# A change to a kernel

A Trainium2 kernel in Tile for eight cores. Each change is traced through the code before it is run; then its result is given, and at the end why.

## The inputs

From the reference program:

~~~python
kernel_name = 'mk_seq_preln_d2_jaxref_r8_324883'
~~~

The reference program's inputs, by name, type and shape, before any split over the cores:

~~~text
L0_attn_x: bfloat16 [2, 1024, 256]
L0_attn_W_attn: bfloat16 [256, 768]
L0_attn_W_proj: bfloat16 [256, 256]
L0_attn_lambda_q1: bfloat16 [256]
L0_attn_lambda_k1: bfloat16 [256]
L0_attn_lambda_q2: bfloat16 [256]
L0_attn_lambda_k2: bfloat16 [256]
L0_ffn_W_syn: bfloat16 [1024, 256]
L0_ffn_b_syn: bfloat16 [1024]
L0_ffn_W_out: bfloat16 [256, 1024]
L0_ffn_b_out: bfloat16 [256]
L0_ffn_gamma: bfloat16 [256]
L0_ffn_beta: bfloat16 [256]
L1_attn_Wq: bfloat16 [256, 2048]
L1_attn_Wk: bfloat16 [256, 2048]
L1_attn_Wv: bfloat16 [256, 2048]
L1_attn_Wo: bfloat16 [2048, 256]
L1_attn_bo: bfloat16 [256]
L1_ffn_w1: bfloat16 [256, 256]
L1_ffn_w3: bfloat16 [256, 256]
L1_ffn_w2: bfloat16 [256, 256]
L1_ffn_wr: bfloat16 [8, 256]
~~~

## The kernel

This version passes the check below. Lines that stand in the diff are not repeated here, as marked.

~~~python
# ... lines 1 to 3 stand in the diff
from concourse import mybir
BF = mybir.dt.bfloat16
F32 = mybir.dt.float32
ALU = mybir.AluOpType
ACT = mybir.ActivationFunctionType
AX = mybir.AxisListType
LAM_INIT = 0.2
EPS = 1e-5
NIT = 16
GROUP = [list(range(8))]
def input_shard_spec():
    return {"L0_attn_x": ("core_a", None, None)}
def _consts():
    ident = np.eye(128, dtype=np.float32)
    sel = np.zeros((2, 2, 2, 128, 128), np.float32)
    for p in range(2):
# ... lines 20 to 27 stand in the diff
                    sel[0, p, 0, qr, e + 48] = 1
# ... lines 29 to 44 stand in the diff
    for n in range(NIT + 1):
        f[:, 131 + n] = 2.0 ** -(n + 1)
    bm = np.zeros((8, 128, 2), np.float32)
    for r in range(8):
        bm[r, :, r // 4] = 1.0 - LAM_INIT
    return bfc, f, bm
def kernel(tc, ins, outs):
    nc = tc.nc
    out = outs[0]
    x = ins["L0_attn_x"]
    bfc_np, fc_np, bm_np = _consts()
    bfc_d = nc.inline_tensor(bfc_np, name="bfc")
# ... lines 57 to 64 stand in the diff
            tc.psum_pool(name="ps", bufs=2) as ps:
        def ps_s(dt=F32, w=1024):
            return ps.tile([128, w], dt, name="s", tag="s", bufs=2)
        def ps_t(dt=F32, w=512):
            return ps.tile([128, w], dt, name="t", tag="t", bufs=2)
        def ps_o(dt=F32, w=512):
# ... lines 71 to 269 stand in the diff
                ms = slice(p * 128, (p + 1) * 128)
# ... lines 271 to 325 stand in the diff
            cc.wait_inc(rs, inc, acquire=[recv[:]])
        tsT = sb.tile([128, 2, 1024], BF, name="tsT", tag="D4")
        toT = sb.tile([128, 8, 256], BF, name="toT")
        for k in range(2):
            tp = ps_t(BF, 1024)
            for t in range(8):
                PE.transpose(tp[:, t * 128:(t + 1) * 128], tsyn[:, t * 256 + k * 128:t * 256 + (k + 1) * 128], ident)
            S.copy(tsT[:, k, :], tp[:])
        for q in range(2):
            tp = ps_t(BF, 1024)
            for n in range(4):
                for t in range(2):
                    c = 4 * q + n
                    PE.transpose(tp[:, (n * 2 + t) * 128:(n * 2 + t + 1) * 128],
                                 tout[:, t * 1024 + c * 128:t * 1024 + (c + 1) * 128], ident)
            V.tensor_copy(toT[:, 4 * q:4 * q + 4, :].rearrange("p a b -> p (a b)"), tp[:])
        w132T = sb.tile([128, 3, 2, 256], BF, name="w132T")
        for i in range(3):
            tp = ps_t(BF, 1024)
            for k in range(2):
# ... lines 346 to 352 stand in the diff
            PE.transpose(tp[:, k * 8:(k + 1) * 8], wr[:, k * 128:(k + 1) * 128], ident[0:8, 0:8])
        S.copy(wrT[:].rearrange("p a b -> p (a b)"), tp[:, 0:16])
        vaug2 = sb.tile([128, 2, 16, 130], BF, name="vaug2", tag="W8")
        G.memset(vaug2[:, :, :, 64:65], 1.0)
        G.memset(vaug2[:, :, :, 129:130], 1.0)
        kvbd = sb.tile([128, 16, 130], BF, name="kvbd")
        G.memset(kvbd[:], 0.0)
        def ln(dst, src, dst2=None):
            s6 = wk.tile([128, 6], F32, name="s6")
            V.bn_stats(s6[:], src)
            m2 = wk.tile([128, 2], F32, name="m2")
            V.bn_aggr(m2[:], s6[:])
            r = wk.tile([128, 1], F32, name="r")
            S.activation(r[:], m2[:, 1:2], ACT.Ln, bias=epst[:])
            S.activation(r[:], r[:], ACT.Exp, scale=-0.5)
            for d in (dst, dst2):
                if d is not None:
                    V.tensor_scalar(d, src, m2[:, 0:1], r[:], ALU.subtract, ALU.mult)
        def transp(dst, src):
            tp = ps_t(BF, 1024)
            for k in range(2):
                for t in range(2):
                    PE.transpose(tp[:, (k * 2 + t) * 128:(k * 2 + t + 1) * 128], src[:, t, k * 128:(k + 1) * 128],
                                 ident)
            V.tensor_copy(dst[:].rearrange("p a b -> p (a b)"), tp[:, 0:512])
# ... lines 378 to 387 stand in the diff
        transp(xfT, xfb)
        z = sb.tile([128, 2, 1024], F32, name="z", tag="A8")
        tcur, stab = [], []
        for t in range(2):
            zp = ps_s()
            for h in range(2):
                for k in range(2):
                    PE.matmul(zp[:, h * 512:(h + 1) * 512], xfT[:, k, t * 128:(t + 1) * 128],
                              tsT[:, k, h * 512:(h + 1) * 512], start=k == 0, stop=k == 1)
            V.scalar_tensor_tensor(z[:, t, :], zp[:], sca[:, 0:1], bsyn[:], ALU.mult, ALU.add)
            zm = wk.tile([128, 1], F32, name="zm", tag="zm")
            V.tensor_reduce(zm[:], z[:, t, :], AX.X, ALU.max)
            V.tensor_scalar(zm[:], zm[:], 0.0, None, ALU.max)
            sta = sb.tile([128, NIT + 1], F32, name=f"stab{t}")
            V.tensor_scalar(sta[:], fc[:, 131:131 + NIT + 1], zm[:], None, ALU.mult)
            tc_ = sb.tile([128, 1], F32, name=f"tcur{t}")
            V.tensor_copy(tc_[:], sta[:, 0:1])
            tcur.append(tc_)
            stab.append(sta)
        nt1 = sb.tile([128, 1], F32, name="nt1")
        jv = sb.tile([128, 1024], BF, name="jv", tag="Q2a")
        js = sb.tile([128, 1024], BF, name="js", tag="Q2b")
        for n in range(NIT):
            cn = wk.tile([128, 2], F32, name="cn")
            V.tensor_scalar(nt1[:], tcur[1][:], -1.0, None, ALU.mult)
            S.activation(js[:], z[:, 1, :], ACT.Sign, bias=nt1[:], accum_out=cn[:, 1:2])
            V.tensor_scalar(jv[:], z[:, 0, :], tcur[0][:], None, ALU.is_ge, ALU.add, accum_out=cn[:, 0:1])
            for t in range(2):
                d = wk.tile([128, 1], F32, name=f"d{t}")
                V.tensor_scalar(d[:], cn[:, t:t + 1], 101.5 if t == 0 else -820.5, 0.5, ALU.is_ge, ALU.subtract)
                V.scalar_tensor_tensor(tcur[t][:], d[:], stab[t][:, n:n + 1], tcur[t][:], ALU.mult, ALU.add)
        hid = sb.tile([128, 2, 1024], BF, name="hid", tag="B4")
        hT = sb.tile([128, 8, 256], BF, name="hT", tag="C4")
        for t in range(2):
            V.tensor_tensor(tcur[t][:], tcur[t][:], stab[t][:, NIT:NIT + 1], ALU.subtract)
            V.tensor_scalar(tcur[t][:], tcur[t][:], 0.0, None, ALU.max)
            V.scalar_tensor_tensor(hid[:, t, :], z[:, t, :], tcur[t][:], z[:, t, :], ALU.is_ge, ALU.mult)
            tp = ps_t(BF, 1024)
            for n in range(8):
                PE.transpose(tp[:, n * 128:(n + 1) * 128], hid[:, t, n * 128:(n + 1) * 128], ident)
            S.copy(hT[:, :, t * 128:(t + 1) * 128], tp[:].rearrange("p (n q) -> p n q", n=8))
        x2 = sb.tile([128, 2, 256], F32, name="x2")
        hb = sb.tile([128, 2, 256], BF, name="hb")
        for t in range(2):
            yp = ps_o()
            for n in range(8):
                PE.matmul(yp[:, 0:256], hT[:, n, t * 128:(t + 1) * 128], toT[:, n, :], start=n == 0, stop=n == 7)
            y = wk.tile([128, 256], F32, name="y")
            G.tensor_tensor(xf[:, t, :], xf[:, t, :], vecs[:, 0, :], ALU.add)
            V.scalar_tensor_tensor(y[:], yp[:, 0:256], sca[:, 1:2], xf[:, t, :], ALU.mult, ALU.add)
            yn = wk.tile([128, 256], F32, name="yn")
            ln(yn[:], y[:])
            V.tensor_tensor(yn[:], yn[:], vecs[:, 1, :], ALU.mult)
            G.tensor_tensor(x1[:, t, :], x1[:, t, :], vecs[:, 2, :], ALU.add)
            V.tensor_tensor(x2[:, t, :], yn[:], x1[:, t, :], ALU.add)
            ln(hb[:, t, :], x2[:, t, :])
        hbT = sb.tile([128, 2, 256], BF, name="hbT")
        transp(hbT, hb)
        kn = sb.tile([128, 2, 2048], BF, name="kn", tag="T8")
        for t in range(2):
            for i in range(2):
                for c in range(2):
                    pp = ps_s()
                    for h in range(2):
                        cs = c * 1024 + h * 512
                        for k in range(2):
                            PE.matmul(pp[:, h * 512:(h + 1) * 512], hbT[:, k, t * 128:(t + 1) * 128],
                                      wqkv[:, i, k, cs:cs + 512], start=k == 0, stop=k == 1)
                    if i == 0:
                        V.tensor_scalar(kn[:, t, c * 1024:(c + 1) * 1024], pp[:], 0.0, None, ALU.max)
                    else:
                        dst = vaug2[:, t, c * 8:(c + 1) * 8, :].rearrange("p a (b d) -> p a b d", b=2)[:, :, :, 0:64]
                        S.copy(dst, pp[:].rearrange("p (a b d) -> p a b d", a=8, b=2))
        kvs = sb.tile([128, 16, 65], BF, name="kvs")
        def six(pt):
            return pt[:].rearrange("p (b c) -> p b c", b=2)[:, :, 0:390].rearrange("p b (q e) -> p b q e", q=3)
        for g in range(3):
            n = min(6, 16 - 6 * g)
            pp = ps_s()
            for i in range(n):
                base = (i // 3) * 512 + (i % 3) * 130
                hp = 6 * g + i
                for t in range(2):
                    PE.matmul(pp[:, base:base + 130], kn[:, t, hp * 128:(hp + 1) * 128], vaug2[:, t, hp, :],
                              start=t == 0, stop=t == 1)
            for hf, eng in ((0, V.tensor_copy), (1, S.copy)):
                prt = slice(64 * hf, 64 * hf + 64)
                if n == 6:
                    eng(kvs[prt, 6 * g:6 * g + 6, :].rearrange("p (b q) e -> p b q e", b=2),
                        six(pp)[prt, :, :, 65 * hf:65 * hf + 65])
                else:
                    eng(kvs[prt, 6 * g:6 * g + 3, :], six(pp)[prt, 0, :, 65 * hf:65 * hf + 65])
                    eng(kvs[prt, 6 * g + 3:6 * g + 4, :], six(pp)[prt, 1, 0:1, 65 * hf:65 * hf + 65])
        kvall = sb.tile([128, 8, 16 * 65], BF, name="kvall", tag="ex")
        with tc.collective(replica_groups=GROUP, shared_outs=[kvall[:]], sems=1) as cc:
            (rs,) = cc.sems
            inc = cc.remote_dma_broadcast_einops(kvall[:], kvs[:].rearrange("p a b -> p (a b)"), remote_sem=rs,
                                                 repeat="R p f -> S p R f")
            cc.wait_inc(rs, inc, acquire=[kvall[:]])
        qT = sb.tile([128, 16, 256], BF, name="qT")
        for g in range(4):
            pp = ps_s()
            for i in range(4):
                f = g * 4 + i
                for k in range(2):
                    PE.matmul(pp[:, i * 256:(i + 1) * 256], wqkv[:, 2, k, f * 128:(f + 1) * 128], hbT[:, k, :],
                              start=k == 0, stop=k == 1)
            V.tensor_scalar(qT[:, g * 4:(g + 1) * 4, :].rearrange("p a b -> p (a b)"), pp[:], 0.0, None, ALU.max)
        k01 = sb.tile([128, 2, 16 * 65], BF, name="k01", tag="E4")
        V.tensor_tensor(k01[:], kvall[:, bass.ds(b4_v, 2), :], kvall[:, bass.ds(b4_v + 2, 2), :], ALU.add)
        k01v = k01[:].rearrange("p c (a e) -> p c a e", a=16)
        for hf in range(2):
            prt = slice(64 * hf, 64 * hf + 64)
            V.tensor_tensor(kvbd[prt, :, 64 * hf:64 * hf + 64], k01v[prt, 0, :, 0:64], k01v[prt, 1, :, 0:64], ALU.add)
            V.tensor_tensor(kvbd[prt, :, 128 + hf:129 + hf], k01v[prt, 0, :, 64:65], k01v[prt, 1, :, 64:65], ALU.add)
        on = sb.tile([128, 2, 16, 2, 64], BF, name="on", tag="A8")
        oT = sb.tile([128, 16, 256], BF, name="oT")
        for t in range(2):
            for g in range(3):
                n = min(6, 16 - 6 * g)
                pp = ps_s()
                for i in range(n):
                    base = (i // 3) * 512 + (i % 3) * 130
                    hp = 6 * g + i
                    PE.matmul(pp[:, base:base + 130], qT[:, hp, t * 128:(t + 1) * 128], kvbd[:, hp, :],
                              start=True, stop=True)
                v6 = six(pp)
                for b in range(2):
                    m = min(3, n - 3 * b)
                    a0 = 6 * g + 3 * b
                    nr = wk.tile([128, 3, 2], F32, name="nr", tag="nr", bufs=3)
                    V.tensor_scalar(nr[:, 0:m, :], v6[:, b, 0:m, 128:130], 1e-6, None, ALU.max)
                    V.reciprocal(nr[:, 0:m, :], nr[:, 0:m, :])
                    V.tensor_tensor(on[:, t, a0:a0 + m, :, :],
                                    v6[:, b, 0:m, 0:128].rearrange("p q (h e) -> p q h e", h=2),
                                    nr[:, 0:m, :].unsqueeze(3).to_broadcast([128, m, 2, 64]), ALU.mult)
            for g in range(2):
                tp = ps_t(BF, 1024)
                for i in range(8):
                    PE.transpose(tp[:, i * 128:(i + 1) * 128],
                                 on[:, t, g * 8 + i].rearrange("p h e -> p (h e)"), ident)
                S.copy(oT[:, g * 8:(g + 1) * 8, t * 128:(t + 1) * 128], tp[:].rearrange("p (n q) -> p n q", n=8))
        x3 = sb.tile([128, 2, 256], F32, name="x3")
        x3b = sb.tile([128, 2, 256], BF, name="x3b")
        h3 = sb.tile([128, 2, 256], BF, name="h3")
        for t in range(2):
            pp = ps_o()
            for n in range(16):
                PE.matmul(pp[:, 0:256], oT[:, n, t * 128:(t + 1) * 128], wo[:, n, :], start=n == 0, stop=n == 15)
            G.tensor_tensor(x2[:, t, :], x2[:, t, :], vecs[:, 3, :], ALU.add)
# ... lines 538 to 543 stand in the diff
            inc = cc.remote_dma_broadcast_einops(xall[:], x3b[:].rearrange("p a b -> p (a b)"), remote_sem=rs,
                                                 repeat="R p f -> S p R f")
            cc.wait_inc(rs, inc, acquire=[xall[:]])
        of = out.rearrange("a b c -> (a b) c")
# ... lines 548 to 571 stand in the diff
            for k in range(2):
                PE.matmul(lg[:, t * 8:(t + 1) * 8], h3T[:, k, t * 128:(t + 1) * 128], wrT[:, k, :],
                          start=k == 0, stop=k == 1)
        ls = wk.tile([128, 2, 8], F32, name="ls")
        V.tensor_copy(ls[:].rearrange("p a b -> p (a b)"), lg[:, 0:16])
        for t in range(2):
            m8 = wk.tile([128, 8], F32, name="m8")
            V.max(m8[:], ls[:, t, :])
            nm = wk.tile([128, 1], F32, name="nm")
            V.tensor_scalar(nm[:], m8[:, 0:1], -1.0, None, ALU.mult)
            ge = wk.tile([128, 8], F32, name="ge")
            S.activation(ge[:], ls[:, t, :], ACT.Exp, bias=nm[:])
            gs = wk.tile([128, 1], F32, name="gs")
            V.scalar_tensor_tensor(ge[:], ls[:, t, :], m8[:, 1:2], ge[:], ALU.is_ge, ALU.mult, accum_out=gs[:])
            V.reciprocal(gs[:], gs[:])
            V.tensor_scalar(gt[:, t, :], ge[:], gs[:], None, ALU.mult)
        h2 = sb.tile([128, 2, 256], BF, name="h2")
        pp = ps_t()
        for t in range(2):
# ... lines 591 to 597 stand in the diff
                PE.matmul(yp[:, i * 8:(i + 1) * 8], h2[:, t, i * 128:(i + 1) * 128], gt[:, t, :],
                          start=t == 0, stop=t == 1)
        ysb = sb.tile([128, 16], F32, name="ysb")
        V.tensor_copy(ysb[:], yp[:, 0:16])
        yall = sb.tile([128, 8, 16], F32, name="yall")
        with tc.collective(replica_groups=GROUP, shared_outs=[yall[:]], sems=1) as cc:
            (rs,) = cc.sems
            inc = cc.remote_dma_broadcast_einops(yall[:], ysb[:], remote_sem=rs, repeat="R p f -> S p R f")
            cc.wait_inc(rs, inc, acquire=[yall[:]])
        yt = sb.tile([128, 16], F32, name="yt")
        V.tensor_reduce(yt[:], yall[:].rearrange("p r f -> p f r"), AX.X, ALU.add)
        ytb = sb.tile([128, 16], BF, name="ytb")
        V.tensor_copy(ytb[:], yt[:])
        fp = ps_o()
        for k in range(2):
            PE.matmul(fp[0:8, 0:256], ytb[:, k * 8:(k + 1) * 8], w132T[:, 2, k, :], start=k == 0, stop=k == 1)
        fo = sb.tile([8, 256], BF, name="fo")
        V.tensor_tensor(fo[:], fp[0:8, 0:256], x3[0:8, 0, :], ALU.add)
        nc.sync.dma_start(out=of[0:8, :], in_=fo[:])
~~~

## The check

Each version is built for the chip and then run in the instruction-level simulator with its race detector on. The run must end, and the outputs must be finite and agree with the reference within bounds. A version can fail by a data race, a semaphore race, a deadlock, NaN or inf, wrong values, a read of memory that it has not written, or a refusal by the build. The simulator fills memory that was never written with NaN and refuses most reads of bytes that still belong to an earlier tile. Tile gives a tile its slot at its first write; tiles of one tag take their slots in the order in which the code first writes them, while other ready work may be reordered; a deadlock over slots is found when the kernel is built.

## Change 1, to the kernel above

~~~diff
--- before.py
+++ after.py
@@ -1,3 +1,4 @@
+import ml_dtypes
 import numpy as np
 import concourse.bass as bass
 import concourse.tile as tile
@@ -20,8 +21,8 @@
         for a in range(2):
             for g in range(2):
                 for d in range(8):
-                    qr = g * 32 + (2 * p + a) * 8 + d
-                    kr = 64 + qr
+                    qr = g * 64 + (2 * p + a) * 8 + d
+                    kr = 32 + qr
                     e = 64 * a + g * 8 + d
                     sel[0, p, 0, qr, e] = 1
                     sel[0, p, 1, qr, e + 16] = 1
@@ -29,16 +30,14 @@
                     sel[1, p, 0, kr, e] = 1
                     sel[1, p, 0, kr, e + 16] = 1
                     sel[1, p, 1, kr, e + 48] = 1
-    bsel = np.zeros((128, 128), np.float32)
-    for h in range(4):
-        bsel[32 * h + 16, 32 * h:32 * h + 32] = 1
-    mats = [ident] + [sel[q, p, l] for q in range(2) for p in range(2) for l in range(2)] + [bsel]
-    bfc = np.concatenate(mats, axis=1)
+    mats = [ident] + [sel[q, p, l] for q in range(2) for p in range(2) for l in range(2)]
+    bfc = np.concatenate(mats, axis=1).astype(ml_dtypes.bfloat16)
     sc = 8 ** -0.5
     f = np.zeros((128, 3 + 128 + NIT + 1), np.float32)
     f[0:32, 0] = sc
-    f[64:128, 0] = 1.0
-    f[32:64, 1] = -sc
+    f[32:64, 0] = 1.0
+    f[96:128, 0] = 1.0
+    f[64:96, 1] = -sc
     for r in (32, 33, 96, 97):
         f[r, 2] = 1.0
     f[:, 3:131] = ident
@@ -57,8 +56,6 @@
     fc_d = nc.inline_tensor(fc_np, name="fcc")
     bm_d = nc.inline_tensor(bm_np, name="bmask")
     PE, V, S, G = nc.tensor, nc.vector, nc.scalar, nc.gpsimd
-    pid_s = nc.sync.partition_id()
-    j_s = nc.sync.snap(pid_s % 4)
     pid_v = nc.vector.partition_id()
     b4_v = nc.vector.snap((pid_v // 4) * 4)
     with tc.sbuf_pool(name="sb", bufs=1) as sb, tc.sbuf_pool(name="wk", bufs=2) as wk, \
@@ -71,199 +68,220 @@
             return ps.tile([128, w], dt, name="o", tag="o", bufs=1)
         def ps_m(dt=F32, w=512):
             return ps.tile([128, w], dt, name="m", tag="m", bufs=1)
+        ET = mybir.EngineType
+        man = tc.manual_schedule(engines={ET.PE, ET.Activation, ET.DVE, ET.Pool, ET.SP})
+        man.__enter__()
+        S.preload_act_table_set("natural_log_exp_and_others")
         xb = sb.tile([128, 8, 256], BF, name="xb")
         for h in range(2):
             nc.sync.dma_start(out=xb[:, 4 * h:4 * h + 4, :],
                               in_=x[0, 512 * h:512 * h + 512, :].rearrange("(t p) e -> p t e", p=128))
+        cb = sb.tile([128, bfc_np.shape[1]], BF, name="cb")
+        nc.scalar.dma_start(out=cb[:], in_=bfc_d[:])
+        fc = sb.tile([128, fc_np.shape[1]], F32, name="fc")
+        nc.scalar.dma_start(out=fc[:], in_=fc_d[:])
+        lamv = sb.tile([128, 4, 2], BF, name="lamv")
+        for i, n in enumerate(("q1", "k1", "q2", "k2")):
+            G.dma_start(out=lamv[:, i, :], in_=ins["L0_attn_lambda_" + n].rearrange("(p c) -> p c", c=2))
+        pid_s = nc.sync.partition_id()
+        j_s = nc.sync.snap(pid_s % 4)
         wst = sb.tile([128, 2, 192], BF, name="wst")
         wa = ins["L0_attn_W_attn"].rearrange("(k p) n -> p k n", p=128)
-        for i, base in enumerate((0, 256, 128, 384)):
-            nc.sync.dma_start(out=wst[:, :, 32 * i:32 * i + 32], in_=wa[:, :, bass.ds(j_s * 32 + base, 32)])
+        for k in range(2):
+            nc.sync.dma_start(out=wst[:, k, 0:128].rearrange("p (g c) -> p g c", g=4),
+                              in_=wa[:, k, 0:512].rearrange("p (g c) -> p g c", g=4)[:, :, bass.ds(j_s * 32, 32)])
         nc.sync.dma_start(out=wst[:, :, 128:192], in_=wa[:, :, bass.ds(j_s * 64 + 512, 64)])
-        cb = sb.tile([128, bfc_np.shape[1]], BF, name="cb")
-        G.dma_start(out=cb[:], in_=bfc_d[:])
-        fc = sb.tile([128, fc_np.shape[1]], F32, name="fc")
-        nc.scalar.dma_start(out=fc[:], in_=fc_d[:])
-        bm = sb.tile([128, 2], F32, name="bm")
-        nc.sync.dma_start(out=bm[:], in_=bm_d[bass.ds(pid_s, 1)].rearrange("o p c -> (o p) c"))
-        lamv = sb.tile([128, 4, 2], BF, name="lamv")
-        for i, n in enumerate(("q1", "k1", "q2", "k2")):
-            nc.scalar.dma_start(out=lamv[:, i, :], in_=ins["L0_attn_lambda_" + n].rearrange("(p c) -> p c", c=2))
-        xo = sb.tile([128, 2, 256], BF, name="xo")
-        nc.sync.dma_start(out=xo[:], in_=x[0, bass.ds(j_s * 256, 256), :].rearrange("(t p) e -> p t e", p=128))
-        ident = cb[:, 0:128]
-        def sel(q, p, l):
-            o = 128 * (1 + q * 4 + p * 2 + l)
-            return cb[:, o:o + 128]
-        bsel = cb[:, 128 * 9:128 * 10]
-        identf = fc[:, 3:131]
         wsw = sb.tile([128, 4096], BF, name="wsw", tag="W8")
         wsyn = wsw[:, 0:2048].rearrange("p (t d) -> p t d", t=8)
         wout = wsw[:, 2048:4096].rearrange("p (t d) -> p t d", t=2)
-        nc.scalar.dma_start(out=wsyn, in_=ins["L0_ffn_W_syn"].rearrange("(t p) d -> p t d", p=128))
-        nc.scalar.dma_start(out=wout, in_=ins["L0_ffn_W_out"].rearrange("(t p) d -> p t d", p=128))
-        wpp = sb.tile([128, 4, 256], BF, name="wpp")
-        G.memset(wpp[:], 0.0)
-        for hh in range(4):
-            nc.scalar.dma_start(out=wpp[32 * hh:32 * hh + 16, :, :],
-                                in_=ins["L0_attn_W_proj"].rearrange("(j h d) n -> h d j n", j=4, h=4)[hh])
+        nc.sync.dma_start(out=wsyn, in_=ins["L0_ffn_W_syn"].rearrange("(t p) d -> p t d", p=128))
+        nc.sync.dma_start(out=wout, in_=ins["L0_ffn_W_out"].rearrange("(t p) d -> p t d", p=128))
+        bm = sb.tile([128, 2], F32, name="bm")
+        nc.sync.dma_start(out=bm[:], in_=bm_d[bass.ds(pid_s, 1)].rearrange("o p c -> (o p) c"))
+        xo = sb.tile([128, 2, 256], BF, name="xo")
+        nc.sync.dma_start(out=xo[:], in_=x[0, bass.ds(j_s * 256, 256), :].rearrange("(t p) e -> p t e", p=128))
+        wpj = sb.tile([128, 2, 256], BF, name="wpj")
+        nc.sync.dma_start(out=wpj[:], in_=ins["L0_attn_W_proj"].rearrange("(k p) n -> p k n", p=128))
         bsyn = sb.tile([128, 1024], BF, name="bsyn")
-        nc.scalar.dma_start(out=bsyn[:], in_=ins["L0_ffn_b_syn"][:].partition_broadcast(128))
+        nc.sync.dma_start(out=bsyn[:], in_=ins["L0_ffn_b_syn"][:].partition_broadcast(128))
+        w132 = sb.tile([128, 3, 2, 256], BF, name="w132")
+        for i, n in enumerate(("w1", "w3", "w2")):
+            nc.sync.dma_start(out=w132[:, i], in_=ins["L1_ffn_" + n].rearrange("(t p) d -> p t d", p=128))
+        wr = sb.tile([8, 256], BF, name="wr")
+        nc.sync.dma_start(out=wr[:], in_=ins["L1_ffn_wr"][:])
         vecs = sb.tile([128, 4, 256], BF, name="vecs")
         for i, n in enumerate(("L0_ffn_b_out", "L0_ffn_gamma", "L0_ffn_beta", "L1_attn_bo")):
-            nc.scalar.dma_start(out=vecs[:, i, :], in_=ins[n][:].partition_broadcast(128))
+            nc.sync.dma_start(out=vecs[:, i, :], in_=ins[n][:].partition_broadcast(128))
         wqkv = sb.tile([128, 3, 2, 2048], BF, name="wqkv")
         for i, n in enumerate(("Wk", "Wv", "Wq")):
             nc.sync.dma_start(out=wqkv[:, i], in_=ins["L1_attn_" + n].rearrange("(k p) n -> p k n", p=128))
         wo = sb.tile([128, 16, 256], BF, name="wo")
         nc.sync.dma_start(out=wo[:], in_=ins["L1_attn_Wo"].rearrange("(k p) n -> p k n", p=128))
-        w132 = sb.tile([128, 3, 2, 256], BF, name="w132")
-        for i, n in enumerate(("w1", "w3", "w2")):
-            nc.scalar.dma_start(out=w132[:, i], in_=ins["L1_ffn_" + n].rearrange("(t p) d -> p t d", p=128))
-        wr = sb.tile([8, 256], BF, name="wr")
-        nc.scalar.dma_start(out=wr[:], in_=ins["L1_ffn_wr"][:])
+        ident = cb[:, 0:128]
+        def sel(q, p, l):
+            o = 128 * (1 + q * 4 + p * 2 + l)
+            return cb[:, o:o + 128]
+        identf = fc[:, 3:131]
         onesm = sb.tile([128, 128], BF, name="onesm")
         V.memset(onesm[:], 1.0 / 256)
         onesf = sb.tile([128, 128], F32, name="onesf")
         V.memset(onesf[:], 1.0)
         epst = sb.tile([128, 1], F32, name="epst")
         V.memset(epst[:], EPS)
-        zt = []
+        zt, qbz = [], []
         for i in range(2):
             z_ = sb.tile([128, 2, 2, 64], BF, name=f"ztile{i}")
             G.memset(z_[:], 0.0)
             zt.append(z_)
-        vaug = sb.tile([128, 8, 4, 32], BF, name="vaug")
-        G.memset(vaug[:], 0.0)
+            b_ = sb.tile([128, 2, 2, 128], BF, name=f"qbz{i}")
+            G.memset(b_[:], 0.0)
+            qbz.append(b_)
+        vaug = sb.tile([128, 8, 4, 17], BF, name="vaug")
         G.memset(vaug[:, :, :, 16:17], 1.0)
+        xT = sb.tile([128, 2, 1024], BF, name="xT", tag="E4")
+        st = sb.tile([128, 8, 6], F32, name="st")
+        mv = sb.tile([128, 8, 2], F32, name="mv")
+        r8 = sb.tile([128, 8], F32, name="r8")
+        for hf in range(2):
+            tp = ps_t(BF, 1024)
+            for t in range(4):
+                for k in range(2):
+                    PE.transpose(tp[:, (k * 4 + t) * 128:(k * 4 + t + 1) * 128],
+                                 xb[:, 4 * hf + t, k * 128:(k + 1) * 128], ident)
+            for t in range(4):
+                V.bn_stats(st[:, 4 * hf + t, :], xb[:, 4 * hf + t, :])
+            S.copy(xT[:, :, hf * 512:(hf + 1) * 512], tp[:].rearrange("p (k q) -> p k q", k=2))
+            for t in range(4):
+                V.bn_aggr(mv[:, 4 * hf + t, :], st[:, 4 * hf + t, :])
+        S.activation(r8[:], mv[:, :, 1], ACT.Ln, bias=epst[:])
+        S.activation(r8[:], r8[:], ACT.Exp, scale=-0.5)
         lp = wk.tile([128, 2, 2], F32, name="lp")
         V.tensor_tensor(lp[:], lamv[:, 0:4:2, :], lamv[:, 1:4:2, :], ALU.mult)
         lr = wk.tile([128, 2], F32, name="lr")
         V.tensor_reduce(lr[:], lp[:], AX.X, ALU.add)
-        lps = ps_m()
+        mps = ps_m()
+        for k in range(2):
+            PE.matmul(mps[:, 0:192], onesm[:], wst[:, k, :], start=k == 0, stop=k == 1)
+        wc = sb.tile([128, 2, 192], F32, name="wc")
+        whi = sb.tile([128, 2, 192], BF, name="whi")
+        wlo = sb.tile([128, 2, 192], BF, name="wlo")
+        V.tensor_tensor(wc[:], wst[:], mps[:, 0:192].unsqueeze(1).to_broadcast([128, 2, 192]), ALU.subtract)
+        V.tensor_copy(whi[:], wc[:])
+        V.tensor_tensor(wlo[:], wc[:], whi[:], ALU.subtract)
+        qk = ps_s()
+        for n, (w, k) in enumerate(((whi, 0), (whi, 1), (wlo, 0), (wlo, 1))):
+            PE.matmul(qk[:, 0:512], w[:, k, 0:128], xT[:, k, 0:512], start=n == 0, stop=n == 3)
+        lps = ps_o()
         PE.matmul(lps[:, 0:2], onesf[:], lr[:], start=True, stop=True)
+        rbp = ps_s()
+        for t in range(8):
+            PE.matmul(rbp[:, t * 128:(t + 1) * 128], r8[:, t:t + 1].to_broadcast([128, 128]), identf,
+                      start=True, stop=True)
+        for n, (w, k) in enumerate(((whi, 0), (whi, 1), (wlo, 0), (wlo, 1))):
+            PE.matmul(qk[:, 512:1024], w[:, k, 0:128], xT[:, k, 512:1024], start=n == 0, stop=n == 3)
         le = wk.tile([128, 2], F32, name="le")
         S.activation(le[:], lps[:, 0:2], ACT.Exp)
         lam = wk.tile([128, 1], F32, name="lam")
         V.scalar_tensor_tensor(lam[:], le[:, 0:1], LAM_INIT, le[:, 1:2], ALU.add, ALU.subtract)
         svec = sb.tile([128, 1], F32, name="svec")
         V.scalar_tensor_tensor(svec[:], fc[:, 1:2], lam[:], fc[:, 0:1], ALU.mult, ALU.add)
-        mps = ps_m()
-        for k in range(2):
-            PE.matmul(mps[:, 0:192], onesm[:], wst[:, k, :], start=k == 0, stop=k == 1)
-        wc = sb.tile([128, 2, 192], F32, name="wc")
-        whi = sb.tile([128, 2, 192], BF, name="whi")
-        wlo = sb.tile([128, 2, 192], BF, name="wlo")
-        for k in range(2):
-            V.tensor_tensor(wc[:, k, :], wst[:, k, :], mps[:, 0:192], ALU.subtract)
-        V.tensor_copy(whi[:], wc[:])
-        V.tensor_tensor(wlo[:], wc[:], whi[:], ALU.subtract)
-        xT = sb.tile([128, 2, 1024], BF, name="xT", tag="E4")
-        st = sb.tile([128, 8, 6], F32, name="st")
-        mv = sb.tile([128, 8, 2], F32, name="mv")
-        for k in range(2):
-            tp = ps_t(BF, 1024)
-            for t in range(8):
-                PE.transpose(tp[:, t * 128:(t + 1) * 128], xb[:, t, k * 128:(k + 1) * 128], ident)
-            if k == 0:
-                S.copy(xT[:, k, :], tp[:])
-            else:
-                V.tensor_copy(xT[:, k, :], tp[:])
-        for t in range(8):
-            V.bn_stats(st[:, t, :], xb[:, t, :])
-            V.bn_aggr(mv[:, t, :], st[:, t, :])
-        r8 = sb.tile([128, 8], F32, name="r8")
-        S.activation(r8[:], mv[:, :, 1], ACT.Ln, bias=epst[:])
-        S.activation(r8[:], r8[:], ACT.Exp, scale=-0.5)
-        rbp = ps_s()
-        for t in range(8):
-            PE.matmul(rbp[:, t * 128:(t + 1) * 128], r8[:, t:t + 1].to_broadcast([128, 128]), identf,
-                      start=True, stop=True)
         rb = sb.tile([128, 1024], F32, name="rb", tag="B4")
-        S.copy(rb[:], rbp[:])
-        qk = ps_s()
-        for h in range(2):
-            n = 0
-            for w in (whi, wlo):
-                for k in range(2):
-                    PE.matmul(qk[:, h * 512:(h + 1) * 512], w[:, k, 0:128], xT[:, k, h * 512:(h + 1) * 512],
-                              start=n == 0, stop=n == 3)
-                    n += 1
         qkf = sb.tile([128, 1024], F32, name="qkf", tag="C4")
         qhi = sb.tile([128, 1024], BF, name="qhi", tag="Q2a")
         qlo = sb.tile([128, 1024], BF, name="qlo", tag="Q2b")
         for h in range(2):
             hs = slice(h * 512, (h + 1) * 512)
-            V.scalar_tensor_tensor(qkf[:, hs], qk[:, hs], svec[:], rb[:, hs], ALU.mult, ALU.mult)
+            S.activation(rb[:, hs], rbp[:, hs], ACT.Copy, scale=svec[:])
+        for h in range(2):
+            hs = slice(h * 512, (h + 1) * 512)
+            V.tensor_tensor(qkf[:, hs], qk[:, hs], rb[:, hs], ALU.mult)
             S.copy(qhi[:, hs], qkf[:, hs])
             V.tensor_tensor(qlo[:, hs], qkf[:, hs], qhi[:, hs], ALU.subtract)
-        qa, ka = [], []
-        for p in range(2):
-            q_ = sb.tile([128, 1024], BF, name=f"qa{p}")
-            k_ = sb.tile([128, 1024], BF, name=f"ka{p}")
-            for which, dst in ((1, k_), (0, q_)):
-                e = ps_s()
-                for h in range(2):
-                    hs = slice(h * 512, (h + 1) * 512)
-                    PE.matmul(e[:, hs], sel(which, p, 0), qhi[:, hs], start=True, stop=False)
-                    PE.matmul(e[:, hs], sel(which, p, 1), qlo[:, hs], start=False, stop=True)
-                if which == 1:
-                    S.activation(dst[:], e[:], ACT.Identity, bias=fc[:, 2:3])
+        qa = [sb.tile([128, 1024], BF, name=f"qa{p}") for p in range(2)]
+        ka = [sb.tile([128, 1024], BF, name=f"ka{p}") for p in range(2)]
+        def expand(which, p, hv, hs_):
+            dst = (qa, ka)[which][p]
+            e = ps_s()
+            for h in hs_:
+                hs = slice(h * 512, (h + 1) * 512)
+                PE.matmul(e[:, hs], sel(which, p, 0), qhi[:, hs], start=True, stop=False)
+                PE.matmul(e[:, hs], sel(which, p, 1), qlo[:, hs], start=False, stop=True)
+            hs = slice(hs_[0] * 512, (hs_[-1] + 1) * 512)
+            if which == 1:
+                if hv:
+                    V.tensor_scalar(dst[:, hs], e[:, hs], fc[:, 2:3], None, ALU.add)
                 else:
-                    S.copy(dst[:], e[:])
-            qa.append(q_)
-            ka.append(k_)
+                    S.activation(dst[:, hs], e[:, hs], ACT.Identity, bias=fc[:, 2:3])
+            elif hv:
+                V.tensor_copy(dst[:, hs], e[:, hs])
+            else:
+                S.copy(dst[:, hs], e[:, hs])
+        expand(0, 0, 0, (0,))
+        expand(1, 0, 1, (0,))
+        expand(1, 0, 0, (1,))
+        expand(0, 1, 1, (0,))
+        expand(1, 1, 0, (0, 1))
+        expand(0, 0, 1, (1,))
+        expand(0, 1, 0, (1,))
         vps = ps_t()
         for t in range(8):
             for k in range(2):
                 PE.matmul(vps[:, t * 64:(t + 1) * 64], xT[:, k, t * 128:(t + 1) * 128], whi[:, k, 128:192],
                           start=k == 0, stop=k == 1)
-        for t in range(8):
-            V.tensor_scalar(vaug[:, t, :, 0:16], vps[:, t * 64:(t + 1) * 64].rearrange("p (h d) -> p h d", h=4),
-                            r8[:, t:t + 1], None, ALU.mult)
+        V.tensor_tensor(vaug[:, :, :, 0:16], vps[:].rearrange("p (t h d) -> p t h d", t=8, h=4),
+                        r8[:].unsqueeze(2).unsqueeze(3).to_broadcast([128, 8, 4, 16]), ALU.mult)
         absum = sb.tile([128, 2], F32, name="absum")
         junk = sb.tile([128, 2048], BF, name="junk", tag="D4")
-        S.activation(junk[:], wsw[:, 0:2048], ACT.Abs, accum_out=absum[:, 0:1])
-        S.activation(junk[:], wsw[:, 2048:4096], ACT.Abs, accum_out=absum[:, 1:2])
-        aps = ps_m()
-        PE.matmul(aps[:, 0:2], onesf[:], absum[:], start=True, stop=True)
         sca = sb.tile([128, 2], F32, name="sca")
-        V.tensor_scalar(sca[:], aps[:, 0:2], 1.0 / (1024 * 256), None, ALU.mult)
         thr = sb.tile([128, 2], F32, name="thr")
-        V.tensor_scalar(thr[:], sca[:], 1e-8, 0.5, ALU.add, ALU.mult)
         nthr = sb.tile([128, 2], F32, name="nthr")
-        V.tensor_scalar(nthr[:], thr[:], -1.0, None, ALU.mult)
         tern = sb.tile([128, 4096], BF, name="tern", tag="T8")
         tsyn = tern[:, 0:2048]
         tout = tern[:, 2048:4096]
-        ta = sb.tile([128, 512], BF, name="ta")
-        tb = sb.tile([128, 512], BF, name="tb")
-        def ternary_chunk(i):
-            w, dst, c = ((wsw[:, 0:2048], tsyn, 0), (wsw[:, 2048:4096], tout, 1))[i // 4]
-            sl = slice((i % 4) * 512, (i % 4 + 1) * 512)
-            src = w[:, sl]
-            G.tensor_scalar(ta[:], src, thr[:, c:c + 1], None, ALU.is_gt)
-            G.tensor_scalar(tb[:], src, nthr[:, c:c + 1], None, ALU.is_lt)
-            G.tensor_tensor(dst[:, sl], ta[:], tb[:], ALU.subtract)
-        send = sb.tile([128, 8, 256], BF, name="send")
-        recv = sb.tile([128, 8, 256], BF, name="recv")
-        mxs = {}
-        def s_pair(u, p):
-            if p == 0:
-                mxs[u] = wk.tile([128, 4], F32, name="mx", tag="mx", bufs=3)
-            tl = [ps_s(), ps_s()]
-            for h in range(2):
-                for a in range(2):
-                    PE.matmul(tl[a][:, h * 512:(h + 1) * 512], qa[p][64 * a:64 * a + 64, u * 128:(u + 1) * 128],
-                              ka[p][64 * a:64 * a + 64, h * 512:(h + 1) * 512], start=True, stop=True)
+        ta = sb.tile([128, 256], BF, name="ta")
+        tb = sb.tile([128, 256], BF, name="tb")
+        def scales():
+            S.activation(junk[:], wsw[:, 0:2048], ACT.Abs, accum_out=absum[:, 0:1])
+            S.activation(junk[:], wsw[:, 2048:4096], ACT.Abs, accum_out=absum[:, 1:2])
+            aps = ps_o()
+            PE.matmul(aps[:, 0:2], onesf[:], absum[:], start=True, stop=True)
+            asb = wk.tile([128, 2], F32, name="asb")
+            S.copy(asb[:], aps[:, 0:2])
+            G.tensor_scalar(sca[:], asb[:], 1.0 / (1024 * 256), None, ALU.mult)
+            G.tensor_scalar(thr[:], sca[:], 1e-8, 0.5, ALU.add, ALU.mult)
+            G.tensor_scalar(nthr[:], thr[:], -1.0, None, ALU.mult)
+        def ternary_op(i):
+            i, o = i // 3, i % 3
+            c = i // 8
+            sl = slice(i * 256, (i + 1) * 256)
+            src = wsw[:, sl]
+            if o == 0:
+                G.tensor_scalar(ta[:], src, thr[:, c:c + 1], None, ALU.is_gt)
+            elif o == 1:
+                G.tensor_scalar(tb[:], src, nthr[:, c:c + 1], None, ALU.is_lt)
+            else:
+                G.tensor_tensor(tern[:, sl], ta[:], tb[:], ALU.subtract)
+        send = sb.tile([128, 8, 128], BF, name="send")
+        recv = sb.tile([128, 8, 128], BF, name="recv")
+        mxs, ops, pts = {}, {}, {}
+        def s_tile(n):
+            u, p, h = n // 4, (n // 2) % 2, n % 2
+            if n % 4 == 0:
+                mxs[u] = wk.tile([128, 2, 2, 2], F32, name="mx", tag="mx", bufs=3)
+            tl = ps_s()
             for a in range(2):
-                V.tensor_reduce(mxs[u][:, 2 * p + a:2 * p + a + 1], tl[a][:], AX.X, ALU.max, negate=True)
-        qbs = {}
-        def max_rows(u):
+                PE.matmul(tl[:, a * 512:(a + 1) * 512], qa[p][64 * a:64 * a + 64, u * 128:(u + 1) * 128],
+                          ka[p][64 * a:64 * a + 64, h * 512:(h + 1) * 512], start=True, stop=True)
+            V.tensor_reduce(mxs[u][:, p, :, h], tl[:].rearrange("p (a k) -> p a k", a=2), AX.X, ALU.max, negate=True)
+        def z_ops(u):
             z_ = zt[u % 2]
-            mx = mxs[u][:].rearrange("p (a b) -> p a b", a=2)
-            G.tensor_copy(z_[:, :, :, 32], mx)
-            G.tensor_tensor(z_[:, :, :, 33], mx, z_[:, :, :, 32], ALU.subtract)
+            mx = mxs[u]
+            mm = wk.tile([128, 2, 2], F32, name="mm", tag="mm")
+            G.tensor_tensor(mm[:], mx[:, :, :, 0], mx[:, :, :, 1], ALU.min)
+            G.tensor_copy(z_[:, :, :, 32], mm[:])
+            G.tensor_tensor(z_[:, :, :, 33], mm[:], z_[:, :, :, 32], ALU.subtract)
+        def z_mm(u):
+            z_ = zt[u % 2]
             us = slice(u * 128, (u + 1) * 128)
             m = ps_m()
             for p in range(2):
@@ -271,55 +289,66 @@
                 PE.matmul(m[:, ms], sel(0, p, 0), qhi[:, us], start=True, stop=False)
                 PE.matmul(m[:, ms], sel(0, p, 1), qlo[:, us], start=False, stop=False)
                 PE.matmul(m[:, ms], z_[:, p].rearrange("p a c -> p (a c)"), ident, start=False, stop=True)
-            qb = wk.tile([128, 256], BF, name="qb", tag="qb")
-            S.copy(qb[:], m[:, 0:256])
-            qbs[u] = qb
-        ops = {}
-        def st_pair(u, p):
-            qb = qbs[u]
-            if p == 0:
+            for a in range(2):
+                r_ = slice(64 * a, 64 * a + 64)
+                S.copy(qbz[u % 2][r_, :, a, :], m[r_, 0:256].rearrange("p (b q) -> p b q", b=2))
+        def st_tile(i):
+            u, p, c = i // 8, (i // 4) % 2, i % 4
+            tl = ps_t()
+            for kk in range(2):
+                kt = 2 * c + kk
+                PE.matmul(tl[:, kk * 256:(kk + 1) * 256], ka[p][:, kt * 128:(kt + 1) * 128],
+                          qbz[u % 2][:, p].rearrange("p a q -> p (a q)"), start=True, stop=True)
+            pt = wk.tile([128, 512], BF, name="pt", tag="pt", bufs=4)
+            S.activation(pt[:], tl[:], ACT.Exp)
+            pts[i] = pt
+        def pv(i):
+            u, p, c = i // 8, (i // 4) % 2, i % 4
+            if i % 8 == 0:
                 ops[u] = ps_o()
-            o = ops[u]
-            for c in range(2):
-                tl = [ps_t(), ps_t()]
-                for i in range(4):
-                    kt = c * 4 + i
-                    for a in range(2):
-                        PE.matmul(tl[a][:, i * 128:(i + 1) * 128], ka[p][64 * a:64 * a + 64, kt * 128:(kt + 1) * 128],
-                                  qb[64 * a:64 * a + 64, p * 128:(p + 1) * 128], start=True, stop=True)
-                pts = []
+            for kk in range(2):
                 for a in range(2):
-                    pt = wk.tile([128, 512], BF, name="pt", tag="pt", bufs=4)
-                    S.activation(pt[:], tl[a][:], ACT.Exp)
-                    pts.append(pt)
-                for i in range(4):
-                    kt = c * 4 + i
-                    for a in range(2):
-                        h = 2 * p + a
-                        PE.matmul(o[32 * h:32 * h + 32, 0:128], vaug[:, kt, h, :], pts[a][:, i * 128:(i + 1) * 128],
-                                  start=kt == 0, stop=kt == 7)
+                    h = 2 * p + a
+                    PE.matmul(ops[u][:, h * 17:(h + 1) * 17], pts[i][:, kk * 256 + a * 128:kk * 256 + (a + 1) * 128],
+                              vaug[:, 2 * c + kk, h, :], start=(i % 8 == 0 and kk == 0 and a == 0),
+                              stop=(i % 8 == 7 and kk == 1 and a == 1), skip_group_check=True)
         def finish(u):
-            o = ops[u]
-            osb = wk.tile([128, 128], BF, name="osb")
-            S.copy(osb[:], o[:, 0:128])
-            m = ps_m()
-            PE.matmul(m[:, 0:128], bsel, osb[:], start=True, stop=True)
-            rc = wk.tile([128, 128], F32, name="rc")
-            V.reciprocal(rc[:], m[:, 0:128])
-            s, c = u // 2, (u % 2) * 128
+            osb = wk.tile([128, 4, 17], F32, name="osb")
+            S.copy(osb[:].rearrange("p h d -> p (h d)"), ops[u][:, 0:68])
+            rcm = wk.tile([128, 2, 4], F32, name="rcm")
+            G.tensor_tensor(rcm[:], bm[:].unsqueeze(2).to_broadcast([128, 2, 4]),
+                            osb[:, :, 16].unsqueeze(1).to_broadcast([128, 2, 4]), ALU.divide)
+            s, c = u // 2, (u % 2) * 64
             for b in range(2):
-                V.scalar_tensor_tensor(send[:, 4 * b + s, c:c + 128], osb[:], bm[:, b:b + 1], rc[:],
-                                       ALU.mult, ALU.mult)
-        s_pair(0, 0)
-        s_pair(0, 1)
-        for u in range(8):
-            max_rows(u)
-            for p in range(2):
-                if u < 7:
-                    s_pair(u + 1, p)
-                st_pair(u, p)
-            ternary_chunk(u)
-            finish(u)
+                G.tensor_tensor(send[:, 4 * b + s, c:c + 64].rearrange("p (h d) -> p h d", h=4), osb[:, :, 0:16],
+                                rcm[:, b, :].unsqueeze(2).to_broadcast([128, 4, 16]), ALU.mult)
+        tern_i = 0
+        for n in range(32 + 8):
+            if n < 32:
+                s_tile(n)
+                if n % 4 == 3:
+                    z_ops(n // 4)
+            if n == 3:
+                scales()
+            if n >= 5 and n % 4 == 1 and (n - 5) // 4 < 8:
+                z_mm((n - 5) // 4)
+            g = n - 6
+            if g >= 0:
+                for i in (2 * g, 2 * g + 1):
+                    if i < 64:
+                        st_tile(i)
+                    if 0 <= i - 2 < 64:
+                        pv(i - 2)
+                    if i - 2 >= 0 and (i - 2) % 8 == 7 and i - 2 < 64:
+                        finish((i - 2) // 8)
+                for _ in range(2):
+                    if n >= 7 and tern_i < 48:
+                        ternary_op(tern_i)
+                        tern_i += 1
+        while tern_i < 48:
+            ternary_op(tern_i)
+            tern_i += 1
+        man.__exit__(None, None, None)
         with tc.collective(replica_groups=GROUP, shared_outs=[recv[:]], sems=1) as cc:
             (rs,) = cc.sems
             inc = cc.remote_dma_broadcast_einops(recv[:], send[:], remote_sem=rs, rearrange="R P S F -> S P R F")
@@ -346,7 +375,8 @@
                 for t in range(2):
                     PE.transpose(tp[:, (k * 2 + t) * 128:(k * 2 + t + 1) * 128],
                                  w132[:, i, t, k * 128:(k + 1) * 128], ident)
-            S.copy(w132T[:, i].rearrange("p a b -> p (a b)"), tp[:, 0:512])
+            S.activation(w132T[:, i].rearrange("p a b -> p (a b)"), tp[:, 0:512], ACT.Copy,
+                         scale=1.0 if i == 0 else 0.5)
         wrT = sb.tile([128, 2, 8], BF, name="wrT")
         tp = ps_t(BF, 1024)
         for k in range(2):
@@ -378,10 +408,16 @@
         x1 = sb.tile([128, 2, 256], F32, name="x1")
         xf = sb.tile([128, 2, 256], F32, name="xf")
         xfb = sb.tile([128, 2, 256], BF, name="xfb")
+        att = sb.tile([128, 2, 256], BF, name="att")
+        V.tensor_tensor(att[:].rearrange("p t (j c) -> p j t c", j=4),
+                        recv[:, 0:4, :].rearrange("p j (t c) -> p j t c", t=2),
+                        recv[:, 4:8, :].rearrange("p j (t c) -> p j t c", t=2), ALU.add)
+        attT = sb.tile([128, 2, 256], BF, name="attT")
+        transp(attT, att)
         for t in range(2):
             pp = ps_o()
-            for r in range(8):
-                PE.matmul(pp[:, 0:256], recv[:, r, t * 128:(t + 1) * 128], wpp[:, r % 4, :], start=r == 0, stop=r == 7)
+            for k in range(2):
+                PE.matmul(pp[:, 0:256], attT[:, k, t * 128:(t + 1) * 128], wpj[:, k, :], start=k == 0, stop=k == 1)
             V.tensor_tensor(x1[:, t, :], pp[:, 0:256], xo[:, t, :], ALU.add)
             ln(xf[:, t, :], x1[:, t, :], xfb[:, t, :])
         xfT = sb.tile([128, 2, 256], BF, name="xfT")
@@ -538,6 +574,7 @@
             V.tensor_tensor(x3[:, t, :], pp[:, 0:256], x2[:, t, :], ALU.add)
             S.copy(x3b[:, t, :], x3[:, t, :])
             ln(h3[:, t, :], x3[:, t, :])
+        S.preload_act_table_set("exp_and_others")
         xall = sb.tile([128, 8, 512], BF, name="xall", tag="ex")
         with tc.collective(replica_groups=GROUP, shared_outs=[xall[:]], sems=1) as cc:
             (rs,) = cc.sems
@@ -548,24 +585,21 @@
         nc.sync.dma_start(out=of[8:128, :], in_=xall[8:128, 0, 0:256])
         nc.sync.dma_start(out=of[128:256, :], in_=xall[:, 0, 256:512])
         for r in range(1, 8):
-            eng = nc.sync if r % 2 else nc.scalar
-            eng.dma_start(out=of[r * 256:(r + 1) * 256, :].rearrange("(t p) e -> p t e", p=128),
-                          in_=xall[:, r, :].rearrange("p (t e) -> p t e", t=2))
+            nc.sync.dma_start(out=of[r * 256:(r + 1) * 256, :].rearrange("(t p) e -> p t e", p=128),
+                              in_=xall[:, r, :].rearrange("p (t e) -> p t e", t=2))
         h3T = sb.tile([128, 2, 256], BF, name="h3T")
         transp(h3T, h3)
-        def silu(dst, src, w):
+        def silu2(dst, src, w):
             e = wk.tile([128, w], F32, name="sig", tag="sig")
-            S.activation(e[:], src, ACT.Exp, scale=-1.0)
-            V.tensor_scalar(e[:], e[:], 1.0, None, ALU.add)
-            V.reciprocal(e[:], e[:])
-            V.tensor_tensor(dst, src, e[:], ALU.mult)
+            S.activation(e[:], src, ACT.Tanh, scale=0.5)
+            V.scalar_tensor_tensor(dst, e[:], 1.0, src, ALU.add, ALU.mult)
         h1T = sb.tile([128, 2, 256], BF, name="h1T")
         pp = ps_t()
         for i in range(2):
             for k in range(2):
                 PE.matmul(pp[:, i * 256:(i + 1) * 256], w132T[:, 0, k, i * 128:(i + 1) * 128], h3T[:, k, :],
                           start=k == 0, stop=k == 1)
-        silu(h1T[:].rearrange("p a b -> p (a b)"), pp[:], 512)
+        silu2(h1T[:].rearrange("p a b -> p (a b)"), pp[:], 512)
         lg = ps_m()
         gt = sb.tile([128, 2, 8], BF, name="gt")
         for t in range(2):
@@ -591,7 +625,7 @@
             for k in range(2):
                 PE.matmul(pp[:, t * 256:(t + 1) * 256], h1T[:, k, t * 128:(t + 1) * 128], w132T[:, 1, k, :],
                           start=k == 0, stop=k == 1)
-        silu(h2[:].rearrange("p a b -> p (a b)"), pp[:], 512)
+        silu2(h2[:].rearrange("p a b -> p (a b)"), pp[:], 512)
         yp = ps_m()
         for i in range(2):
             for t in range(2):
~~~

### Trace

1. Hunks in order.
- Constants: `sel` row indices, `bsel` dropped, `bfc` cast to bf16, `f` scale rows moved.
- `pid_s`/`j_s` move below the first loads.
- Head: `manual_schedule` opens over five engines, loads move between queues, `wst` gets a new column order, `wpj` replaces `wpp`, `qbz` is added, `vaug` shrinks to 17 columns.
- Attention: half expansions, `s_tile`, `z_ops`, `z_mm`, `st_tile`, `pv`, `finish` and `ternary_op` replace the pair helpers; `send`/`recv` are halved.
- Tail: `w132T` scaled, `att`/`attT` added, table preload, output DMAs on sync only, `silu2`.

2. Do the new rows match the new `wst`? The old bases (0, 256, 128, 384) put q in rows 0-63 and k in rows 64-127. The source is now read as `(g c)` with g=4, so row blocks 0-31, 32-63, 64-95, 96-127 hold columns from 0 (q1), 128 (k1), 256 (q2), 384 (k2). `qr = g * 64 + ...` covers 0-31 and 64-95, and `kr = 32 + qr` covers 32-63 and 96-127. `f` gives sc to rows 0-31, 1.0 to both k blocks, and -sc in column 1 to rows 64-95. All agree; the slice at j=3 ends at 96+32=128.

3. Is the DMA of `bfc` legal off gpsimd? The Trainium skill ties a casting DMA to SWDGE. The table is now bf16 and `cb` is BF, so `nc.scalar.dma_start` does not cast. `cb` has 9 blocks, and `sel` reads at most block 8. `fc` and `bm` are F32 on both sides.

4. Projection. `wc` subtracts `mps` broadcast over k, with one PSUM input. `qk` half 0 finishes its four-matmul group, then `lps` (tag o) and `rbp` (second s slot) are written, then `qk` half 1, in another bank. `rb` is `rbp` times `svec[:]` by Copy; does an AP scale fit? ScalarE takes a `[128,1]` pointer scale by the Trainium skill, though it notes special operand handling for Copy without stating a ban. The product `qk*rb` equals the former `qk*svec*rb`. `svec` is written by V before S reads it.

5. Expansions: qa0 halves by calls 1 and 6, ka0 by 2 and 3, qa1 by 4 and 7, ka1 by 5. Every half is written before `s_tile(0)`. For `hs_=(1,)` only e[:, 512:1024] is written, and only that is read.

6. `s_tile(n)`: n=0 gives u=0,p=0,h=0; n=13 gives u=3,p=0,h=1; n=31 gives u=7,p=1,h=1. The row tiles at partitions 0 and 64 could collide in one bank; a=0 writes columns 0-511 and a=1 columns 512-1023, each 2 KiB, so different banks. The reduce writes `mxs[u][:, p, :, h]`, two negated maxima. All eight fields are set by n%4==3, when `z_ops` takes the min, which is the negated overall max. G touches only SBUF there.

7. Does `z_mm` overwrite a buffer still in use? `z_mm(u)` runs at n=5+4u; `st_tile` for u covers i=8u..8u+7 at n=4u+6..4u+9. `z_ops(u+2)` comes at n=4u+11 and `z_mm(u+2)` at n=4u+13, and Tile tracks these dependencies anyway. For u=7, `z_mm` is at n=33, inside the range of 40. In `m`, p=1's start clears only bits after p=0's group has ended; its data stay.

8. `qbz` content: rows 64a..64a+63 get only column block a, and the G memset zeroes the other block. A K=128 product with `ka[p]` therefore gives head a alone in columns kk*256 + a*128. Rows 32, 33 of each half carry the negated max against ones in ka, as before.

9. `pv`: four heads share one bank of `ops[u]`. `start` is true only at i%8==0, kk=0, a=0, the first matmul issued there. The Trainium skill says that this clears bits over the whole bank for the written quadrants, here all four, and a later group with clear bits overwrites in its own columns. The groups use columns 0-16, 17-33, 34-50, 51-67, so each first write overwrites, and later ones add. PE matmuls complete in program order. The copy reads exactly 0:68.

10. Can the fixed order deadlock over slots? A tile blocks only if it is used after its slot's next owner is written.
- s: `qk` and `rbp` fill two slots, and no third s tile is written until both are read.
- t: one st tile at a time, read at once.
- o: `lps`, `aps` (n=3), then `ops[0]` at i=2 (n=7); `finish(u)` precedes `ops[u+1]`.
- m: one `m`, copied in the same helper.
- `pt`: i, i-1, i-2 are live, against four slots. `mx`: three slots for at most two live.
No engine order opposes the printed order, so no cycle forms. i=65 at n=38 runs `pv(63)` and `finish(7)`.

11. `finish` reads `osb[:, :, 16]`, the sum from the ones column of `vaug`; columns 0:16 come from the 4-D multiply. So 17 columns are all written without the old memset. `rcm` is bm divided by the sum, which is at least about one. `send` is covered: s=0..3, c=0 or 64, b=0,1 give 8 blocks of 128.

12. Ternary: i//3 runs 0..15, 256 columns each, with c=1 from 2048. `thr` is written at n=3, and the first use is at n=7. Two operations per trip over n=7..39 exceed 48. `asb` moves `aps` out of PSUM before G.

13. `att`: `recv` block j holds t-major 64 columns; the view writes column j*64+h*16+d, the `W_proj` row order of the former `(j h d)`. Exactly one of blocks j and j+4 is nonzero by `bm`, so the bf16 sum is exact. `transp` is defined above, and `wpj` is split (k p) to match.

14. `silu2` gives (tanh(x/2)+1)x, twice silu. h1 doubled meets w3 halved, and h2 doubled meets w2 halved; index 0 keeps 1.0. Tanh and Exp share `exp_and_others` by the Trainium skill, and `w132T` uses Copy. Could the preload be moved above a remaining Ln? Loads are normally placed as needed.

15. Space: `wpp`, `send`, `recv`, `vaug`, `ta`, `tb`, `qb` and `rc` shrink or go, outweighing `qbz`, `wpj`, `att` and `attT`.

16. Weighing: no fault was followed to a failure. The riskiest new access is the shared-bank accumulation in `pv`, closed by the single `start=(i % 8 == 0 and kk == 0 and a == 0)`. Residual doubt lies with builder acceptance: Copy with a pointer scale, divide on gpsimd. A pass is forecast.

Verdict before the run: it passes the check (chance of passing: 82 in 100).

### Result

The version was refused by the build.

~~~text
AssertionError: tensor_tensor on nc.gpsimd: min with in0 dt.float32, in1 dt.float32 and out dt.float32 has no Pool-engine datapath: with a floating-point out the Pool engine runs only pow, or add, subtract and mult on floating-point inputs (neuron-cc: NCC_IBIR766 "the Pool engine only supports pow/add/subtract/mult for float TensorTensor", or NCC_IXCG966 / NCC_IXCG083 when in0 is a 32- or 64-bit integer); use nc.vector.tensor_tensor
~~~

## Trying a fix

The message names a `tensor_tensor` on `nc.gpsimd` with `min`, both inputs and the output float32: Pool runs only pow, add, subtract and mult there. The only such line is `G.tensor_tensor(mm[:], mx[:, :, :, 0], mx[:, :, :, 1], ALU.min)` in `z_ops`, which the change added when it split each row maximum over two key halves; it is first reached at n=3. Step 6 checked its meaning and its memory, not the operation. The repair can take the minimum elsewhere: VectorE, which the message names, has just written `mx`, so only that line moves. `finish` repeats the slip with `ALU.divide` into the float32 tile `rcm`, reached later. There VectorE can supply the reciprocal of `osb[:, :, 16]` and Pool keeps a multiply. The other printed Pool `tensor_tensor` lines use add, subtract or mult.

~~~diff
--- before.py
+++ after.py
@@ -278,5 +278,5 @@
             mx = mxs[u]
             mm = wk.tile([128, 2, 2], F32, name="mm", tag="mm")
-            G.tensor_tensor(mm[:], mx[:, :, :, 0], mx[:, :, :, 1], ALU.min)
+            V.tensor_tensor(mm[:], mx[:, :, :, 0], mx[:, :, :, 1], ALU.min)
             G.tensor_copy(z_[:, :, :, 32], mm[:])
             G.tensor_tensor(z_[:, :, :, 33], mm[:], z_[:, :, :, 32], ALU.subtract)
@@ -316,7 +316,9 @@
             osb = wk.tile([128, 4, 17], F32, name="osb")
             S.copy(osb[:].rearrange("p h d -> p (h d)"), ops[u][:, 0:68])
+            rc = wk.tile([128, 4], F32, name="rc")
+            V.reciprocal(rc[:], osb[:, :, 16])
             rcm = wk.tile([128, 2, 4], F32, name="rcm")
             G.tensor_tensor(rcm[:], bm[:].unsqueeze(2).to_broadcast([128, 2, 4]),
-                            osb[:, :, 16].unsqueeze(1).to_broadcast([128, 2, 4]), ALU.divide)
+                            rc[:].unsqueeze(1).to_broadcast([128, 2, 4]), ALU.mult)
             s, c = u // 2, (u % 2) * 64
             for b in range(2):
~~~

No printed Pool `tensor_tensor` keeps an operation that the message excludes. Under the manual order VectorE now waits in `finish` for ScalarE's `osb` copy, but that copy needs only work printed before it, so no cycle arises. `rc` adds 16 bytes of data per buffer, two buffers in all. What remains is a fault that the refusal hid, in the shared-bank `pv` group or the later lines, which had not yet been built; that keeps some doubt. Chance of passing: 83 in 100.

The patched version passed the check.

The build accepts the patched version and the check passes, so the refusal is cured; it was not run on a chip. The hunk in `finish` had no run of its own, so the pass does not prove that `ALU.divide` would be refused. The patch keeps the split maximum and the rest of the change; it gives up only having the join and the division on gpsimd, and VectorE's fixed order now waits for `osb`.

## Why change 1 failed

The rule comes from the build's message: a gpsimd `tensor_tensor` with a floating-point output runs only pow, or add, subtract and mult on floating-point inputs. Before the change, `s_pair` reduced each head's 1024 key columns in one `V.tensor_reduce`, so no join was needed, and `finish` took its reciprocal on `V`.

On a chip. The build refuses this version, so no program exists and nothing reaches a chip.

The trace in hindsight. Step 6 missed the fault. It met "`z_ops` takes the min" and checked what the minimum means and that "G touches only SBUF there", both rightly; whether Pool has a float `min` was not asked. Step 11 passed over `ALU.divide` the same way, looking at the size of the sum. Step 16 did name "divide on gpsimd" as doubt about builder acceptance, but left `min` out, though `min` is traced first, and still forecast a pass. The patched version has neither operation on G.

The printed code offered a sign: the earlier kernel's printed G `tensor_tensor` calls use only `ALU.subtract` and `ALU.add`, so `min` and `divide` were both new to that engine and call. So was `ALU.mult`, which the list allows; being new is a reason to check, not a fault.

The pointer scale on Copy, the other doubt of step 16, proved harmless: the patched version keeps it and passes.

To carry over. When a change moves elementwise work to gpsimd, check the ALU operation and dtypes of each new `tensor_tensor` as well as its memory: with a floating-point output the build's message allows only pow, or add, subtract and mult on floating-point inputs.
